# A change to a kernel

A Trainium2 kernel in raw Bass for eight cores. Each change is traced through the code before it is run; then its result is given, and at the end why.

## The inputs

The reference program's inputs, by name, type and shape, before any split over the cores:

~~~text
L0_attn_x: float32 [8, 4096, 1024]
L0_attn_W: float32 [1024, 1024]
L0_attn_b: float32 [1024]
L0_ffn_w1: float32 [4096, 1024]
L0_ffn_b1: float32 [4096]
L0_ffn_w2: float32 [1024, 4096]
L0_ffn_b2: float32 [1024]
L1_attn_Wk: float32 [1024, 1024]
L1_attn_Wv: float32 [1024, 1024]
L1_attn_Wo: float32 [1024, 1024]
L1_attn_freqs: float32 [1024]
L1_ffn_W_in: float32 [2040, 1024]
L1_ffn_b_in: float32 [2040]
L1_ffn_W_out: float32 [1024, 2040]
~~~

## The kernel

This version passes the check below. Parts that the changes do not touch are left out, as marked.

~~~python
import contextlib
import math
import numpy as np
import ml_dtypes
import concourse.bass as bass
import concourse.mybir as mybir
from concourse.bass_utils import run_bass_kernel_spmd
F32 = mybir.dt.float32
BF16 = mybir.dt.bfloat16
I32 = mybir.dt.int32
F8 = mybir.dt.float8e4
AF = mybir.ActivationFunctionType
ALU = mybir.AluOpType
AX = mybir.AxisListType
D = 1024
T = 4096
NKT = 8
NTT = 32
NCH = 8
TREE_DEPTH = 7
TREE_PAR = 8
N_NODES = 255
N_INNER = 127
NTILE = 2 * TREE_PAR
TWO_PI = 6.283185307179586
C1 = float(np.float32(6.28125))
C2 = float(np.float32(TWO_PI - 6.28125))
C3 = float(np.float32(TWO_PI - 6.28125 - float(np.float32(TWO_PI - 6.28125))))
INV2PI = float(np.float32(1.0 / TWO_PI))
HALF_PI = float(np.float32(math.pi / 2))
PI_F = float(np.float32(math.pi))
TWOPI_F = float(np.float32(TWO_PI))
# ... lines 33 to 35 left out
def _tree_slots():
    src = np.full(NTILE * 128, -1, dtype=np.int64)
# ... lines 38 to 43 left out
def _tree_paths():
    inner = np.zeros((128, 128), dtype=np.float32)
    leaf = np.zeros((128, 128), dtype=np.float32)
    need = np.zeros((128, 2), dtype=np.float32)
    for n in range(N_NODES):
        c, mat, col, which = n, inner, n, 0
        if n >= N_INNER:
            mat, col, which = leaf, n - N_INNER, 1
# ... lines 52 to 115 left out
        self.nc, self.es, self.block = nc, es, block
# ... lines 117 to 119 left out
def barrier(ctx):
    bl = ctx.block
    ctx.bars += 1
    n = ctx.bars
    def meet(me):
        def prog(eng):
            eng.nop().then_inc(ctx.bar[me], 1)
            for other in range(5):
                if other != me:
                    eng.wait_ge(ctx.bar[other], n)
        return prog
    bl.sync(meet(0))
    bl.tensor(meet(1))
    bl.vector(meet(2))
    bl.scalar(meet(3))
    bl.gpsimd(meet(4))
# ... lines 136 to 152 left out
def stage_attn(ctx, x_dram, xn_dram, e_dram, x1p_dram):
    nc, bl, es = ctx.nc, ctx.block, ctx.es
    base = (nc.sbuf_base + 31) // 32 * 32
    K = 1024
    def at(name, cols, dtype, off):
        return nc.alloc_sbuf_tensor_at("at_" + name, [128, cols], dtype, offset=base + off)
# ... lines 159 to 162 left out
    xn = at("xn", 2 * D, BF16, 160 * K)
# ... lines 164 to 172 left out
    ident = at("ident", 128, BF16, 198 * K + 2304)
# ... lines 174 to 189 left out
    def sem(name):
        return es.enter_context(nc.semaphore("at_" + name))
    es_ps = contextlib.ExitStack()
    pfe = [es_ps.enter_context(nc.psum_tensor("at_fe%d" % b, [128, 1024], F32)) for b in range(2)]
    ptx = [es_ps.enter_context(nc.psum_tensor("at_tx%d" % b, [128, 512], F32)) for b in range(2)]
    ptf = [es_ps.enter_context(nc.psum_tensor("at_tf%d" % b, [128, 512], F32)) for b in range(2)]
# ... lines 196 to 209 left out
    pe_mr, pe_t, pe_z, pe_c = sem("pe_mr"), sem("pe_t"), sem("pe_z"), sem("pe_c")
    act_sq, act_fe, act_tf = sem("act_sq"), sem("act_fe"), sem("act_tf")
    act_mr, act_x = sem("act_mr"), sem("act_x")
    dve_st, dve_ag, dve_rs, dve_n, dve_tx = sem("dve_st"), sem("dve_ag"), sem("dve_rs"), sem("dve_n"), sem("dve_tx")
    dve_mx, dve_cm, dve_ct, dve_nm, dve_dg = sem("dve_mx"), sem("dve_cm"), sem("dve_ct"), sem("dve_nm"), sem("dve_dg")
    dve_sub, dve_te, dve_z, dve_zr = sem("dve_sub"), sem("dve_te"), sem("dve_z"), sem("dve_zr")
    dve_inv, dve_o, dve_1 = sem("dve_inv"), sem("dve_o"), sem("dve_1")
    gp_0, gp_band, gp_b = sem("gp_0"), sem("gp_band"), sem("gp_b")
    N_C = 5
    n_half = 2 * _sb(7, 7) + 2
    def bands(a, b, r):
        lo = (4 * a + r) * 128 - 9 - 512 * b
        c0, c1 = max(lo, 0), min(lo + 146, 512)
# ... lines 223 to 314 left out
    def pe_prog(tensor):
        def turn_x(i):
# ... lines 317 to 319 left out
            dst = ptx[i % 2].bitcast(BF16)
# ... lines 321 to 324 left out
        def turn_f(i):
# ... lines 326 to 328 left out
            dst = ptf[i % 2].bitcast(BF16)
# ... lines 330 to 347 left out
        def turn_a(s, pos, h):
# ... lines 349 to 356 left out
            dst = ptx[u % 2].bitcast(BF16)
# ... lines 358 to 449 left out
    def act_prog(scalar):
# ... lines 451 to 474 left out
        def weigh(s, pos):
            g = 8 * s + pos
            t, turned = FILL[s][pos]
            if turned:
# ... lines 479 to 488 left out
                for r in range(4):
                    ins = scalar.activation(out=a16[:, (ri % 2) * 2048 + r * 512:(ri % 2) * 2048 + (r + 1) * 512],
                                            in_=ein[g % 3][:, r * 512:(r + 1) * 512], func=AF.Exp,
                                            bias=nm[:, 4 * s + r:4 * s + r + 1],
# ... lines 493 to 508 left out
        for q in range(NCH):
            for j in range(NKT):
                u = use_f(q, j)
                scalar.wait_ge(pe_f, 8 * q + j + 1)
                scalar.activation(out=fC[:, q * 4096 + j * 512:q * 4096 + (j + 1) * 512], in_=bank(u), func=AF.Identity,
                                  bias=bcol[:, j:j + 1]).then_inc(act_fe, 1)
# ... lines 515 to 533 left out
    def dve_prog(vector):
# ... lines 535 to 719 left out
        for s in range(NCH):
# ... lines 721 to 731 left out
            for _, kind, n in sorted(order):
                if kind == 1:
                    rows(4 * s + n)
                elif s + 1 < NCH:
                    item(s + 1, n)
                    after(s + 1, n - 1)
            if s + 1 < NCH:
                after(s + 1, 7)
# ... lines 740 to 749 stand in the diff
    sw2 = at("sw2", NTT * 1024, F8, 32 * K)
    wst = at("wst", 4 * 4096, BF16, 64 * K)
    xc = at("xc", 2 * NKT * 512, BF16, 128 * K)
    hC = at("hC", NTT * 512, BF16, 144 * K)
    xo = at("xo", 4 * D, F32, 176 * K)
    a2 = at("a2", D, F32, 192 * K)
    xnb = at("xnb", 2 * D, BF16, 196 * K)
    xs = at("xs", 2 * D, BF16, 200 * K)
    ident = at("ident", 128, BF16, 204 * K)
    ones = at("ones", 128, F32, 204 * K + 256)
# ... lines 760 to 766 left out
    def sem(name):
        return es.enter_context(nc.semaphore("ff_" + name))
    es_ps = contextlib.ExitStack()
    ph = [es_ps.enter_context(nc.psum_tensor("ff_ph%d" % b, [128, 512], F32)) for b in range(2)]
    pt = [es_ps.enter_context(nc.psum_tensor("ff_pt%d" % b, [128, 512], F32)) for b in range(2)]
    po = [es_ps.enter_context(nc.psum_tensor("ff_po%d" % b, [128, 1024], F32)) for b in range(2)]
# ... lines 773 to 777 left out
    st_x = [sem("st_x%d" % b) for b in range(4)]
    st_n = [sem("st_n%d" % b) for b in range(2)]
    pe_a, pe_h, pe_o, pe_t = sem("pe_a"), sem("pe_h"), sem("pe_o"), sem("pe_t")
    act_s, act_h = sem("act_s"), sem("act_h")
    dve_0, dve_1, dve_2, dve_a1, dve_a2 = sem("dve_0"), sem("dve_1"), sem("dve_2"), sem("dve_a1"), sem("dve_a2")
    dve_o, dve_x, dve_b, dve_g = sem("dve_o"), sem("dve_x"), sem("dve_b"), sem("dve_g")
    dve_p, dve_i, dve_n, dve_t, act_q = sem("dve_p"), sem("dve_i"), sem("dve_n"), sem("dve_t"), sem("act_q")
    xn_src = xn_dram.rearrange("p (k t) -> p k t", k=NKT)
    xn1_out = xn1_dram.rearrange("p (k t) -> p k t", k=NKT)
    def sync_prog(sync):
        d = ctx.t
        def load_xc(q):
            sync.dma_start(out=xc[:, (q % 2) * 4096:(q % 2 + 1) * 4096].rearrange("p (k t) -> p k t", k=NKT),
# ... lines 791 to 796 stand in the diff
        load_xc(1)
        for i in range(4):
            load_x(i)
        for i in range(NTT + 2):
            if i >= 2:
                j = i - 2
                sync.wait_ge(dve_t, j + 1)
                sync.dma_start(out=xn1_out[:, :, j * 128:(j + 1) * 128],
                               in_=xs[:, (j % 2) * D:(j % 2 + 1) * D].rearrange("p (k t) -> p k t", k=NKT)).then_inc(st_n[j % 2], 16)
                if j + 4 < NTT:
# ... lines 807 to 821 stand in the diff
        for c in range(16):
            if c >= 4:
                gpsimd.wait_ge(act_s, c - 3)
            w = wst[:, (c % 4) * 4096:(c % 4 + 1) * 4096]
            if c < 8:
                gpsimd.dma_start(out=w.rearrange("p (k n) -> p k n", k=NKT),
                                 in_=d["d_w1T"].rearrange("(k p) n -> p k n", p=128)[:, :, c * 512:(c + 1) * 512]).then_inc(ld_w1[c], 16)
# ... lines 829 to 834 stand in the diff
            tensor.wait_ge(dve_n, i + 1)
            if i >= 2:
                tensor.wait_ge(dve_t, i - 1)
            else:
                tensor.wait_ge(dve_a2, 1)
            dst = pt[i % 2].bitcast(BF16)
            for k in range(NKT):
                ins = tensor.transpose(dst[:, k * 128:(k + 1) * 128],
                                       xnb[:, (i % 2) * D + k * 128:(i % 2) * D + (k + 1) * 128], ident[:])
            ins.then_inc(pe_t, 1)
        tensor.wait_ge(dve_0, 1)
        tensor.wait_ge(ld_c, 32)
        for q in range(NCH):
# ... lines 848 to 867 left out
            for s in range(4):
                i = 4 * q + s
                if i >= 2:
                    tensor.wait_ge(dve_o, i - 1)
                for n in range(2):
                    for j in range(NTT):
                        if s == 0 and n == 0:
                            if q == 0 and j % 4 == 0:
                                tensor.wait_ge(act_s, 8 + j // 4 + 1)
                            if j == 0 or j >= NTT - 2:
                                tensor.wait_ge(act_h, NTT * q + max(j + 1, NTT - 2))
                        ins = tensor.matmul(po[i % 2][:, n * 512:(n + 1) * 512],
                                            hC[:, j * 512 + s * 128:j * 512 + (s + 1) * 128],
                                            sw2[:, j * 1024 + n * 512:j * 1024 + (n + 1) * 512],
                                            start=(j == 0), stop=(j == NTT - 1))
                    if s == 0 and n == 0 and q:
                        turn(i - 1)
                ins.then_inc(pe_o, 1)
                if i == 0:
                    tensor.wait_ge(dve_2, 8)
                    tensor.wait_ge(dve_a1, 8)
                    for n in range(2):
                        ins = tensor.matmul(pt[n][:], ones[:], sum2[:, n * 512:(n + 1) * 512], start=True, stop=True)
# ... lines 891 to 897 stand in the diff
            scalar.wait_ge(ld_w1[c], 16)
            scalar.wait_ge(dve_1, c + 1)
            scalar.activation(out=sw1[:].rearrange("p (k n) -> p k n", k=NKT)[:, :, c * 512:(c + 1) * 512],
                              in_=wst[:, (c % 4) * 4096:(c % 4 + 1) * 4096].rearrange("p (k n) -> p k n", k=NKT), func=AF.Sign, saturate=False).then_inc(act_s, 1)
        def gelu(q, j):
            r = NTT * q + j
            scalar.wait_ge(pe_h, r + 1)
            if q == 0 and j % 4 == 0:
                scalar.wait_ge(dve_a1, j // 4 + 1)
            if q and j == 0:
                scalar.wait_ge(pe_o, 4 * q)
            scalar.activation(out=hC[:, j * 512:(j + 1) * 512], in_=ph[r % 2][:], func=AF.Gelu,
                              scale=a1[:, j:j + 1], bias=b1[:, j:j + 1]).then_inc(act_h, 1)
        def root(i):
# ... lines 912 to 917 stand in the diff
        for c in range(8):
            if c + 1 < 8:
                sign1(c + 1)
            for j in range(4):
                gelu(0, 4 * c + j)
        for c in range(8):
            scalar.wait_ge(ld_w2[c], 16)
            scalar.wait_ge(dve_2, c + 1)
            scalar.activation(out=sw2[:, c * 4096:(c + 1) * 4096], in_=wst[:, (c % 4) * 4096:(c % 4 + 1) * 4096], func=AF.Sign, saturate=False).then_inc(act_s, 1)
        for q in range(NCH):
            if q:
# ... lines 929 to 934 stand in the diff
    bl.scalar(act_prog)
    def dve_prog(vector):
        def size1(c):
            vector.wait_ge(ld_w1[c], 16)
            if c >= 2:
                vector.wait_ge(pe_a, c - 1)
            vector.tensor_reduce(out=sum1[:, (c % 2) * 512:(c % 2 + 1) * 512],
                                 in_=wst[:, (c % 4) * 4096:(c % 4 + 1) * 4096].rearrange("p (k n) -> p n k", k=NKT),
                                 op=ALU.add, axis=AX.X, apply_absolute_value=True).then_inc(dve_1, 1)
        def alpha1(c):
            vector.wait_ge(pe_a, c + 1)
            vector.tensor_scalar(out=a1[:, 4 * c:4 * c + 4], in0=pt[0][:, 0:4], scalar1=1.0 / D, scalar2=None,
                                 op0=ALU.mult).then_inc(dve_a1, 1)
        def size2(c):
            vector.wait_ge(ld_w2[c], 16)
            w = wst[:, (c % 4) * 4096:(c % 4 + 1) * 4096].rearrange("p (j n) -> p n j", j=4)
            if c == 0:
                vector.tensor_reduce(out=sum2[:], in_=w, op=ALU.add, axis=AX.X, apply_absolute_value=True).then_inc(dve_2, 1)
            else:
                vector.wait_ge(dve_2, c)
                vector.tensor_reduce(out=a2[:], in_=w, op=ALU.add, axis=AX.X, apply_absolute_value=True).then_inc(dve_p, 1)
# ... lines 956 to 971 left out
        def keep(i):
            vector.wait_ge(pe_t, i + 1)
            if i >= 2:
                vector.wait_ge(st_n[i % 2], 16 * (i // 2))
            vector.tensor_copy(out=xs[:, (i % 2) * D:(i % 2 + 1) * D], in_=pt[i % 2].bitcast(BF16)[:]).then_inc(dve_t, 1)
        def normalize(i):
            x = xo[:, (i % 4) * D:(i % 4 + 1) * D]
            c = st[:, (i % 2) * 16:(i % 2 + 1) * 16]
            vector.wait_ge(act_q, i + 1)
            vector.reciprocal(out=c[:, 15:16], in_=c[:, 14:15]).then_inc(dve_i, 1)
            vector.wait_ge(dve_i, i + 1)
            if i >= 2:
# ... lines 984 to 994 stand in the diff
            if i and i % 4 == 0:
                keep(i - 1)
            elif i % 4 >= 2:
                keep(i - 2)
# ... lines 999 to 1001 left out
            vector.tensor_add(out=x, in0=po[i % 2][:], in1=x).then_inc(dve_o, 1)
            vector.wait_ge(dve_o, i + 1)
            vector.bn_stats(out=c[:, 0:6], in_=x[:, 0:512])
            vector.bn_stats(out=c[:, 6:12], in_=x[:, 512:1024]).then_inc(dve_x, 1)
            vector.wait_ge(dve_x, i + 1)
            vector.bn_aggr(out=c[:, 12:14], in_=c[:, 0:12]).then_inc(dve_b, 1)
            if i % 4 != 3 or i == NTT - 1:
# ... lines 1009 to 1075 stand in the diff
        sync.dma_start(
            out=xn[:, b * NKT * 512:(b + 1) * NKT * 512].rearrange("p (k t) -> p k t", k=NKT),
# ... lines 1078 to 1097 stand in the diff
                sync.wait_ge(dve_ev, i + 1)
                sync.dma_start(out=out_dram[i * 128:(i + 1) * 128, :], in_=xo[:, s * D:(s + 1) * D]).then_inc(st_out[s], 16)
            if q + 1 < NCH:
                for s in range(4):
                    i = 4 * (q + 1) + s
                    sync.wait_ge(st_out[s], 16 * (q + 1))
                    sync.dma_start(out=xo[:, s * D:(s + 1) * D], in_=x1_dram[i * 128:(i + 1) * 128, :]).then_inc(ld_x1[s], 16)
        for s in range(4):
# ... lines 1106 to 1123 stand in the diff
                n = 4 * q + h
                pe_, qe_ = ends[:, 0, :, 511], ends[:, 1, :, 511]
                cl, sl = rot[:, 2 * h:2 * h + 2], rot[:, 8 + 2 * h:8 + 2 * h + 2]
                gpsimd.wait_ge(dve_s, 4 * n + 4)
                if n == 0:
                    gpsimd.wait_ge(act_t, 9)
                if n:
                    gpsimd.wait_ge(gp_c, n)
                gpsimd.tensor_mul(out=cprod[:, 0:2], in0=pe_, in1=cl).then_inc(gp_x, 1)
                gpsimd.tensor_mul(out=cprod[:, 2:4], in0=qe_, in1=sl).then_inc(gp_x, 1)
                gpsimd.tensor_mul(out=cprod[:, 4:6], in0=qe_, in1=cl).then_inc(gp_x, 1)
                gpsimd.tensor_mul(out=cprod[:, 6:8], in0=pe_, in1=sl).then_inc(gp_x, 1)
                gpsimd.wait_ge(gp_x, 5 * n + 4)
                gpsimd.tensor_add(out=carry[:, 2 * h:2 * h + 2], in0=cprod[:, 0:2], in1=cprod[:, 2:4]).then_inc(gp_x, 1)
                gpsimd.tensor_sub(out=carry[:, 8 + 2 * h:8 + 2 * h + 2], in0=cprod[:, 4:6], in1=cprod[:, 6:8]).then_inc(gp_c, 1)
    bl.gpsimd(pool_prog)
    def pe_prog(tensor):
        def v_tiles(q):
            tensor.wait_ge(ld_xn[q % 2], 16 * (q // 2 + 1))
            if q == 0:
                tensor.wait_ge(ld_wv, 16)
            x0 = (q % 2) * NKT * 512
            for k in range(NKT):
                if k >= 4:
# ... lines 1148 to 1158 stand in the diff
            for p in range(TREE_PAR):
                for half in range(2):
                    j = 2 * p + half
                    if q == 0 and j % 4 == 0:
                        tensor.wait_ge(ld_win[j // 4], 16)
                    if j >= 4:
                        tensor.wait_ge(act_s, NTILE * q + j - 3)
                    else:
                        tensor.wait_ge(act_v, 8 * q + 4 + j + 1)
                    for c in range(NKT):
                        ins = tensor.matmul(ps[j % 4][:], win[:, c * 2048 + j * 128:c * 2048 + (j + 1) * 128],
                                            xn[:, x0 + c * 512:x0 + (c + 1) * 512], start=(c == 0), stop=(c == NKT - 1))
                    ins.then_inc(pe_l, 1)
                tensor.wait_ge(dve_dec, 8 * q + p + 1)
                for half in range(2):
                    if p:
# ... lines 1175 to 1180 stand in the diff
                v_tiles(q + 1)
# ... lines 1182 to 1187 stand in the diff
                if i >= 2:
                    tensor.wait_ge(dve_ev, i - 1)
                dst = po if s % 2 == 0 else pm
                for n in range(2):
                    for j in range(NTILE):
                        tensor.matmul(dst[:, n * 512:(n + 1) * 512],
                                      msk[:, j * 512 + s * 128:j * 512 + (s + 1) * 128],
                                      wout[:, j * 1024 + n * 512:j * 1024 + (n + 1) * 512], start=(j == 0), stop=False)
                    if s == 0 and n == 0:
                        tensor.wait_ge(dve_r, 4 * (q + 1))
                    r0 = (q % 2) * NKT * 512
                    for k in range(NKT):
                        ins = tensor.matmul(dst[:, n * 512:(n + 1) * 512],
                                            rr[:, r0 + k * 512 + s * 128:r0 + k * 512 + (s + 1) * 128],
                                            wo[:, k * 1024 + n * 512:k * 1024 + (n + 1) * 512], start=False, stop=(k == NKT - 1))
# ... lines 1203 to 1224 stand in the diff
                if q and k % 2 == 0:
                    scalar.wait_ge(dve_q, 4 * (q - 1) + k // 2 + 1)
                scalar.copy(out=vv[:, k * 512:(k + 1) * 512], in_=ps[k % 4][:]).then_inc(act_v, 1)
        v_evict(0)
        for q in range(NCH):
            for j in range(NTILE):
                if j % 2 == 0:
                    scalar.wait_ge(dve_dec, 8 * q + j // 2 + 1)
                else:
                    scalar.wait_ge(pe_l, NTILE * q + j + 1)
                if j >= 4:
# ... lines 1236 to 1312 stand in the diff
            vector.wait_ge(ld_x1[s], 16 * (i // 4 + 1))
            vector.tensor_add(out=xo[:, s * D:(s + 1) * D], in0=(po if s % 2 == 0 else pm)[:],
                              in1=xo[:, s * D:(s + 1) * D]).then_inc(dve_ev, 1)
        def masks(q, p):
            for half in range(2):
                j = 2 * p + half
                vector.wait_ge(pe_m, NTILE * q + j + 1)
                vector.wait_ge(act_s, NTILE * q + j + 1)
# ... lines 1321 to 1328 stand in the diff
                if p >= 2:
                    vector.wait_ge(pe_m, NTILE * q + 2 * (p - 2) + 2)
                elif q:
                    vector.wait_ge(pe_m, NTILE * (q - 1) + 2 * (6 + p) + 2)
                j = 2 * p
                vector.tensor_scalar(out=dec[:, (p % 2) * 512:(p % 2 + 1) * 512], in0=ps[j % 4][:],
# ... lines 1335 to 1341 stand in the diff
                if h:
                    evict(4 * q + h - 1)
            evict(4 * q + 3)
    bl.vector(dve_prog)
IN_NAMES = ["Wn", "w1T", "w2T", "WvT", "WoT", "WinT", "WoutT", "ident", "identf", "eps_col", "b_col", "b1_col", "fr_col",
            "band", "b2_row", "iota512_row", "paths", "need", "halfpi", "bin_col"]
# ... lines 1348 to 1354 left out
def build():
    nc = bass.Bass("TRN2", target_bir_lowering=False)
    es = contextlib.ExitStack()
    with es:
        dram = {}
        for nm in IN_NAMES:
            shape, dt = CONST_SPECS[nm]
            dram["d_" + nm] = nc.dram_tensor(nm, shape, dt, kind="ExternalInput").ap()
        dram["d_x"] = nc.dram_tensor("x", [T, D], F32, kind="ExternalInput").ap()
        for nm, (shape, dt) in HBM_T.items():
            dram["d_" + nm] = nc.dram_tensor(nm, shape, dt, kind="Internal").ap()
        dram["d_out"] = nc.dram_tensor("out", [T, D], F32, kind="ExternalOutput").ap()
        block = es.enter_context(nc.Block())
        ctx = Ctx(nc, es, block)
# ... lines 1369 to 1376 stand in the diff
def kernel(**inputs):
    common, per_core = host_prep(inputs)
    if not _BUILT:
        _BUILT.append(build())
# ... lines 1381 to 1383 left out
~~~

## The check

Each version is built for the chip and then run in the instruction-level simulator with its race detector on. The run must end, and the outputs must be finite and agree with the reference within bounds. A version can fail by a data race, a semaphore race, a deadlock, NaN or inf, wrong values, a read of memory that it has not written, or a refusal by the build. The simulator fills memory that was never written with NaN and refuses most reads of bytes that still belong to an earlier tile.

## Change 1, to the kernel above

~~~diff
--- before.py
+++ after.py
@@ -740,10 +740,56 @@
             rows(4 * s + 3)
     bl.vector(dve_prog)
     es_ps.close()
+def place_fg(ctx):
+    nc, es = ctx.nc, ctx.es
+    base = (nc.sbuf_base + 31) // 32 * 32
+    K = 1024
+    t = {}
+    def at(name, cols, dtype, off):
+        t[name] = nc.alloc_sbuf_tensor_at("fg_" + name, [128, cols], dtype, offset=base + off)
+    at("wout", NTILE * 1024, BF16, 0)
+    at("wo", NKT * 1024, BF16, 32 * K)
+    at("msk", NTILE * 512, BF16, 48 * K)
+    at("win", NKT * NTILE * 128, BF16, 64 * K)
+    at("wv", NKT * 1024, BF16, 96 * K)
+    at("cosu", NKT * 512, BF16, 112 * K)
+    at("sinu", NKT * 512, BF16, 120 * K)
+    at("xn", 2 * NKT * 512, BF16, 128 * K)
+    at("rr", 2 * NKT * 512, BF16, 144 * K)
+    at("vv", NKT * 512, BF16, 160 * K)
+    at("sums", 2 * 1024, F32, 168 * K)
+    at("xo", 4 * D, F32, 176 * K)
+    at("prod", 2 * 1024, BF16, 192 * K)
+    at("acts", 4 * 512, BF16, 196 * K)
+    at("dec", 2 * 512, BF16, 200 * K)
+    at("ang", 2048, F32, 64 * K)
+    at("turn", 2048, F32, 72 * K)
+    at("turni", 2048, I32, 80 * K)
+    at("iota", 512, F32, 88 * K)
+    off = 205 * K + 256
+    for name, cols, dtype, size in (("ones", 512, BF16, 2), ("paths", 256, BF16, 2), ("binc", NTILE, F32, 4),
+                                    ("carry", 16, F32, 4), ("rot", 16, F32, 4), ("need", 2, F32, 4), ("freq", NKT, F32, 4),
+                                    ("cprod", 8, F32, 4), ("halfpi", 1, F32, 4), ("small", 40, F32, 4),
+                                    ("smalli", 8, I32, 4)):
+        at(name, cols, dtype, off)
+        off += (cols * size + 31) // 32 * 32
+    assert base + off <= nc.sbuf_usable_end - 32
+    sems = {}
+    for name in ("ld_const", "ld_iota", "ld_wv", "ld_wo", "ld_wout", "ld_win0", "ld_win1", "ld_win2", "ld_win3", "ld_xn0", "ld_xn1",
+                 "act_t", "dve_t", "dve_chain"):
+        sems[name] = es.enter_context(nc.semaphore("fg_" + name))
+    ctx.fg, ctx.fg_sem = t, sems
 def stage_ffn(ctx, xn_dram, x1p_dram, x1_dram, xn1_dram):
     nc, bl, es = ctx.nc, ctx.block, ctx.es
     base = (nc.sbuf_base + 31) // 32 * 32
     K = 1024
+    fg, fg_sem = ctx.fg, ctx.fg_sem
+    fg_wv, fg_win, fg_wout, fg_wo, fg_xn = fg["wv"], fg["win"], fg["wout"], fg["wo"], fg["xn"]
+    cosu, sinu, ang, turn_, turni, iota = fg["cosu"], fg["sinu"], fg["ang"], fg["turn"], fg["turni"], fg["iota"]
+    freq, halfpi, rot, small, smalli, fg_ones = fg["freq"], fg["halfpi"], fg["rot"], fg["small"], fg["smalli"], fg["ones"]
+    fg_const, fg_iota, fg_t, fg_act, fg_chain = (fg_sem["ld_const"], fg_sem["ld_iota"], fg_sem["dve_t"], fg_sem["act_t"],
+                                                 fg_sem["dve_chain"])
+    fg_ldxn = [fg_sem["ld_xn0"], fg_sem["ld_xn1"]]
     def at(name, cols, dtype, off):
         return nc.alloc_sbuf_tensor_at("ff_" + name, [128, cols], dtype, offset=base + off)
     sw1 = at("sw1", NKT * T, F8, 0)
@@ -791,6 +837,11 @@
                            in_=xn_src[:, :, q * 512:(q + 1) * 512]).then_inc(ld_xc[q % 2], 16)
         def load_x(i):
             sync.dma_start(out=xo[:, (i % 4) * D:(i % 4 + 1) * D], in_=x1p_dram[i * 128:(i + 1) * 128, :]).then_inc(ld_x[i % 4], 16)
+        def load_xn1(q):
+            for b in range(2):
+                sync.wait_ge(st_n[b], 16 * 2 * (q + 1))
+            sync.dma_start(out=fg_xn[:, q * 4096:(q + 1) * 4096].rearrange("p (k t) -> p k t", k=NKT),
+                           in_=xn1_out[:, :, q * 512:(q + 1) * 512]).then_inc(fg_ldxn[q], 16)
         load_xc(0)
         sync.dma_start(out=ident[:], in_=d["d_ident"]).then_inc(ld_c, 16)
         sync.dma_start(out=b1[:], in_=d["d_b1_col"]).then_inc(ld_c, 16)
@@ -807,15 +858,25 @@
                     sync.wait_ge(st_x[j % 4], 16 * (j // 4 + 1))
                     load_x(j + 4)
             if i < NTT:
+                if i == 1:
+                    sync.dma_start(out=freq[:], in_=d["d_fr_col"]).then_inc(fg_const, 16)
+                    sync.dma_start(out=halfpi[:], in_=d["d_halfpi"]).then_inc(fg_const, 16)
+                    sync.dma_start(out=fg["binc"][:], in_=d["d_bin_col"]).then_inc(fg_const, 16)
+                    sync.dma_start(out=fg["paths"][:], in_=d["d_paths"]).then_inc(fg_const, 16)
+                    sync.dma_start(out=fg["need"][:], in_=d["d_need"]).then_inc(fg_const, 16)
+                    sync.wait_ge(act_s, 16)
+                    sync.dma_start(out=iota[:], in_=d["d_iota512_row"][0:1, :].partition_broadcast(128)).then_inc(fg_iota, 16)
                 if i % 4 == 0 and 1 <= i // 4 < NCH - 1:
                     sync.wait_ge(pe_h, NTT * (i // 4))
                     load_xc(i // 4 + 1)
+                if i == 4 * (NCH - 1):
+                    sync.wait_ge(pe_h, NTT * (NCH - 1))
+                    load_xn1(0)
                 sync.wait_ge(dve_x, i + 1)
                 sync.dma_start(out=x1_dram[i * 128:(i + 1) * 128, :], in_=xo[:, (i % 4) * D:(i % 4 + 1) * D]).then_inc(st_x[i % 4], 16)
-        for b in range(4):
-            sync.wait_ge(st_x[b], 16 * NCH)
-        for b in range(2):
-            sync.wait_ge(st_n[b], 16 * NTT // 2)
+                if i == 4 * (NCH - 1):
+                    sync.wait_ge(pe_h, NTT * NCH)
+                    load_xn1(1)
     bl.sync(sync_prog)
     def pool_prog(gpsimd):
         d = ctx.t
@@ -829,6 +890,20 @@
             else:
                 gpsimd.dma_start(out=w.rearrange("p (j n) -> p j n", j=4),
                                  in_=d["d_w2T"].rearrange("(j p) n -> p j n", p=128)[:, 4 * c - 32:4 * c - 28, :]).then_inc(ld_w2[c - 8], 16)
+        gpsimd.wait_ge(act_s, 16)
+        gpsimd.dma_start(out=fg_wv[:].rearrange("p (k n) -> p k n", k=NKT),
+                         in_=d["d_WvT"].rearrange("(k p) n -> p k n", p=128)).then_inc(fg_sem["ld_wv"], 16)
+        gpsimd.wait_ge(fg_act, 9)
+        for g in range(4):
+            gpsimd.dma_start(
+                out=fg_win[:].rearrange("p (k n) -> p k n", k=NKT)[:, :, g * 512:(g + 1) * 512],
+                in_=d["d_WinT"].rearrange("(k p) n -> p k n", p=128)[:, :, g * 512:(g + 1) * 512]).then_inc(fg_sem["ld_win%d" % g], 16)
+        gpsimd.wait_ge(pe_h, NTT * NCH)
+        gpsimd.dma_start(out=fg_wout[:].rearrange("p (k n) -> p k n", k=NTILE),
+                         in_=d["d_WoutT"].rearrange("(k p) n -> p k n", p=128)).then_inc(fg_sem["ld_wout"], 16)
+        gpsimd.wait_ge(pe_o, NTT)
+        gpsimd.dma_start(out=fg_wo[:].rearrange("p (k n) -> p k n", k=NKT),
+                         in_=d["d_WoT"].rearrange("(k p) n -> p k n", p=128)).then_inc(fg_sem["ld_wo"], 16)
     bl.gpsimd(pool_prog)
     def pe_prog(tensor):
         def turn(i):
@@ -891,7 +966,6 @@
                     ins.then_inc(pe_a, 1)
                 if s:
                     turn(i - 1)
-        turn(NTT - 1)
     bl.tensor(pe_prog)
     def act_prog(scalar):
         def sign1(c):
@@ -912,6 +986,21 @@
             c = st[:, (i % 2) * 16:(i % 2 + 1) * 16]
             scalar.wait_ge(dve_b, i + 1)
             scalar.activation(out=c[:, 14:15], in_=c[:, 13:14], func=AF.Sqrt, bias=epsc[:, 0:1]).then_inc(act_q, 1)
+        def table(h):
+            c = slice(h * 2048, (h + 1) * 2048)
+            scalar.wait_ge(fg_t, 1 + h)
+            scalar.activation(out=sinu[:, c], in_=ang[:], func=AF.Sin).then_inc(fg_act, 1)
+            scalar.wait_ge(fg_act, 3 * h + 1)
+            scalar.activation(out=ang[:], in_=ang[:], func=AF.Abs).then_inc(fg_act, 1)
+            scalar.wait_ge(fg_act, 3 * h + 2)
+            scalar.activation(out=cosu[:, c], in_=ang[:], func=AF.Sin, scale=-1.0, bias=halfpi[:, 0:1]).then_inc(fg_act, 1)
+        def table_ends():
+            scalar.wait_ge(fg_t, 3)
+            scalar.activation(out=rot[:, 8:16], in_=small[:, 0:8], func=AF.Sin).then_inc(fg_act, 1)
+            scalar.activation(out=small[:, 8:16], in_=small[:, 0:8], func=AF.Abs).then_inc(fg_act, 1)
+            scalar.wait_ge(fg_act, 8)
+            scalar.activation(out=rot[:, 0:8], in_=small[:, 8:16], func=AF.Sin, scale=-1.0,
+                              bias=halfpi[:, 0:1]).then_inc(fg_act, 1)
         scalar.wait_ge(ld_c, 32)
         scalar.wait_ge(dve_0, 2)
         sign1(0)
@@ -929,6 +1018,12 @@
                 for j in range(NTT):
                     gelu(q, j)
                 root(4 * q - 1)
+            if q == 1:
+                scalar.wait_ge(fg_const, 16 * 5)
+            if 1 <= q <= 2:
+                table(q - 1)
+            if q == 2:
+                table_ends()
             for s in range(3):
                 root(4 * q + s)
         root(NTT - 1)
@@ -984,11 +1079,53 @@
                 vector.wait_ge(pe_t, i - 1)
             vector.tensor_scalar(out=xnb[:, (i % 2) * D:(i % 2 + 1) * D], in0=x, scalar1=c[:, 12:13],
                                  scalar2=c[:, 15:16], op0=ALU.subtract, op1=ALU.mult).then_inc(dve_n, 1)
+        n_t = 0
+        def link(ins):
+            nonlocal n_t
+            n_t += 1
+            ins.then_inc(fg_chain, 1)
+        def angles(th, kf, ki):
+            link(vector.tensor_scalar(out=kf, in0=th, scalar1=INV2PI, scalar2=None, op0=ALU.mult))
+            vector.wait_ge(fg_chain, n_t)
+            link(vector.tensor_copy(out=ki, in_=kf))
+            vector.wait_ge(fg_chain, n_t)
+            link(vector.tensor_copy(out=kf, in_=ki))
+            for c in (C1, C2):
+                vector.wait_ge(fg_chain, n_t)
+                link(vector.scalar_tensor_tensor(out=th, in0=kf, scalar=-c, in1=th, op0=ALU.mult, op1=ALU.add))
+            for lim, op, step in ((PI_F, ALU.is_gt, -TWOPI_F), (-PI_F, ALU.is_lt, TWOPI_F)):
+                vector.wait_ge(fg_chain, n_t)
+                link(vector.tensor_scalar(out=kf, in0=th, scalar1=lim, scalar2=None, op0=op))
+                vector.wait_ge(fg_chain, n_t)
+                link(vector.scalar_tensor_tensor(out=th, in0=kf, scalar=step, in1=th, op0=ALU.mult, op1=ALU.add))
+            vector.wait_ge(fg_chain, n_t)
+            vector.tensor_scalar(out=th, in0=th, scalar1=-PI_F, scalar2=PI_F, op0=ALU.max, op1=ALU.min).then_inc(fg_t, 1)
+        def table(h):
+            if h == 0:
+                link(vector.memset(fg_ones[:], 1.0))
+                vector.wait_ge(fg_const, 16 * 5)
+                vector.wait_ge(fg_iota, 16)
+            else:
+                vector.wait_ge(fg_act, 3 * h)
+            for k in range(4):
+                link(vector.tensor_scalar(out=ang[:, k * 512:(k + 1) * 512], in0=iota[:],
+                                          scalar1=freq[:, 4 * h + k:4 * h + k + 1], scalar2=None, op0=ALU.mult))
+            vector.wait_ge(fg_chain, n_t)
+            angles(ang[:], turn_[:], turni[:])
+        def table_ends():
+            link(vector.tensor_scalar(out=small[:, 0:8], in0=freq[:], scalar1=512.0, scalar2=None, op0=ALU.mult))
+            vector.wait_ge(fg_chain, n_t)
+            angles(small[:, 0:8], small[:, 16:24], smalli[:])
         for i in range(NTT):
             x = xo[:, (i % 4) * D:(i % 4 + 1) * D]
             c = st[:, (i % 2) * 16:(i % 2 + 1) * 16]
             if i and i % 4 == 0:
                 normalize(i - 1)
+            if i == 4:
+                table(0)
+            elif i == 8:
+                table(1)
+                table_ends()
             vector.wait_ge(pe_o, i + 1)
             if i == 0:
                 vector.wait_ge(dve_a2, 1)
@@ -1009,67 +1146,38 @@
                 normalize(i)
             if i % 4 == 3:
                 keep(i - 1)
-        keep(NTT - 1)
     bl.vector(dve_prog)
     es_ps.close()
+    ctx.ff = dict(xnb=xnb, xs=xs, pt1=pt[1], ident=ident, st_n=st_n, st_x=st_x, pe_o=pe_o, pe_t=pe_t, dve_o=dve_o, dve_n=dve_n,
+                  dve_t=dve_t)
 def stage_fg(ctx, xn1_dram, x1_dram, out_dram):
-    nc, bl = ctx.nc, ctx.block
-    base = nc.sbuf_base
-    place = {}
-    def at(name, cols, dtype, nbytes):
-        off = place.get("_end", base)
-        off = (off + 31) // 32 * 32
-        place["_end"] = off + nbytes * cols
-        return nc.alloc_sbuf_tensor_at("fg_" + name, [128, cols], dtype, offset=off)
-    wv = at("wv", NKT * 1024, BF16, 2)
-    wo = at("wo", NKT * 1024, BF16, 2)
-    win = at("win", NKT * NTILE * 128, BF16, 2)
-    wout = at("wout", NTILE * 1024, BF16, 2)
-    xn = at("xn", 2 * NKT * 512, BF16, 2)
-    cosu = at("cosu", NKT * 512, BF16, 2)
-    sinu = at("sinu", NKT * 512, BF16, 2)
-    vv = at("vv", NKT * 512, BF16, 2)
-    prod = at("prod", 2 * 1024, BF16, 2)
-    sums = at("sums", 2 * 1024, F32, 4)
-    acts = at("acts", 4 * 512, BF16, 2)
-    dec = at("dec", 2 * 512, BF16, 2)
-    paths = at("paths", 256, BF16, 2)
-    need = at("need", 2, F32, 4)
-    binc = at("binc", NTILE, F32, 4)
-    freq = at("freq", NKT, F32, 4)
-    ones = at("ones", 512, BF16, 2)
-    carry = at("carry", 16, F32, 4)
-    rot = at("rot", 16, F32, 4)
-    cprod = at("cprod", 8, F32, 4)
-    halfpi = at("halfpi", 1, F32, 4)
-    small = at("small", 40, F32, 4)
-    smalli = at("smalli", 8, I32, 4)
-    scratch = (place["_end"] + 31) // 32 * 32
-    msk = at("msk", NTILE * 512, BF16, 2)
-    rr = at("rr", 2 * NKT * 512, BF16, 2)
-    xo = at("xo", 4 * D, F32, 4)
-    ang = nc.alloc_sbuf_tensor_at("fg_ang", [128, 4096], F32, offset=scratch)
-    turn = nc.alloc_sbuf_tensor_at("fg_turn", [128, 2048], F32, offset=scratch + 16384)
-    turni = nc.alloc_sbuf_tensor_at("fg_turni", [128, 2048], I32, offset=scratch + 24576)
-    iota = nc.alloc_sbuf_tensor_at("fg_iota", [128, 512], F32, offset=scratch + 32768)
-    assert place["_end"] <= nc.sbuf_usable_end - 32, place["_end"]
-    es = ctx.es
+    nc, bl, es = ctx.nc, ctx.block, ctx.es
+    fg, fg_sem, ff = ctx.fg, ctx.fg_sem, ctx.ff
+    wv, wo, win, wout, xn = fg["wv"], fg["wo"], fg["win"], fg["wout"], fg["xn"]
+    cosu, sinu, vv, prod, sums = fg["cosu"], fg["sinu"], fg["vv"], fg["prod"], fg["sums"]
+    acts, dec, paths, need, binc = fg["acts"], fg["dec"], fg["paths"], fg["need"], fg["binc"]
+    ones, carry, rot, cprod = fg["ones"], fg["carry"], fg["rot"], fg["cprod"]
+    msk, rr, xo = fg["msk"], fg["rr"], fg["xo"]
     def sem(name):
         return es.enter_context(nc.semaphore("fg_" + name))
-    ps = [es.enter_context(nc.psum_tensor("fg_ps%d" % b, [128, 512], F32)) for b in range(4)]
+    ps0 = es.enter_context(nc.psum_tensor("fg_ps0", [128, 512], F32))
+    ps1 = es.enter_context(nc.psum_tensor("fg_ps1", [128, 512], F32))
     pm = es.enter_context(nc.psum_tensor("fg_pm", [128, 1024], F32))
+    ps2 = es.enter_context(nc.psum_tensor("fg_ps2", [128, 512], F32))
+    ps3 = es.enter_context(nc.psum_tensor("fg_ps3", [128, 512], F32))
     po = es.enter_context(nc.psum_tensor("fg_po", [128, 1024], F32))
-    ld_const, ld_wv, ld_wo, ld_wout = sem("ld_const"), sem("ld_wv"), sem("ld_wo"), sem("ld_wout")
-    ld_win = [sem("ld_win%d" % g) for g in range(4)]
-    ld_xn = [sem("ld_xn%d" % b) for b in range(2)]
+    ps = [ps0, ps1, ps2, ps3]
+    ld_const, ld_wv, ld_wo, ld_wout = fg_sem["ld_const"], fg_sem["ld_wv"], fg_sem["ld_wo"], fg_sem["ld_wout"]
+    ld_win = [fg_sem["ld_win%d" % g] for g in range(4)]
+    ld_xn = [fg_sem["ld_xn%d" % b] for b in range(2)]
     ld_x1 = [sem("ld_x1%d" % b) for b in range(4)]
     st_out = [sem("st_out%d" % b) for b in range(4)]
     pe_l, pe_m, pe_v, pe_o = sem("pe_l"), sem("pe_m"), sem("pe_v"), sem("pe_o")
-    act_s, act_v, act_t = sem("act_s"), sem("act_v"), sem("act_t")
-    dve_t, dve_dec, dve_msk, dve_ev = sem("dve_t"), sem("dve_dec"), sem("dve_msk"), sem("dve_ev")
+    act_s, act_v, act_t = sem("act_s"), sem("act_v"), fg_sem["act_t"]
+    dve_dec, dve_msk, dve_ev = sem("dve_dec"), sem("dve_msk"), sem("dve_ev")
     dve_p, dve_q, dve_s, dve_m, dve_r = sem("dve_p"), sem("dve_q"), sem("dve_s"), sem("dve_m"), sem("dve_r")
     gp_c, gp_x, gp_0 = sem("gp_c"), sem("gp_x"), sem("gp_0")
-    N_CONST = 6
+    N_CONST = 5
     xn_src = xn1_dram.rearrange("p (k t) -> p k t", k=NKT)
     def load_xn(sync, q):
         b = q % 2
@@ -1078,20 +1186,18 @@
             in_=xn_src[:, :, q * 512:(q + 1) * 512]).then_inc(ld_xn[b], 16)
     def sync_prog(sync):
         d = ctx.t
-        sync.dma_start(out=freq[:], in_=d["d_fr_col"]).then_inc(ld_const, 16)
-        sync.dma_start(out=iota[:], in_=d["d_iota512_row"][0:1, :].partition_broadcast(128)).then_inc(ld_const, 16)
-        sync.dma_start(out=binc[:], in_=d["d_bin_col"]).then_inc(ld_const, 16)
-        sync.dma_start(out=paths[:], in_=d["d_paths"]).then_inc(ld_const, 16)
-        sync.dma_start(out=need[:], in_=d["d_need"]).then_inc(ld_const, 16)
-        sync.dma_start(out=halfpi[:], in_=d["d_halfpi"]).then_inc(ld_const, 16)
-        load_xn(sync, 0)
-        load_xn(sync, 1)
-        sync.wait_ge(act_t, 9)
         for i in range(4):
+            sync.wait_ge(ff["st_x"][i], 16 * NCH)
             sync.dma_start(out=xo[:, i * D:(i + 1) * D], in_=x1_dram[i * 128:(i + 1) * 128, :]).then_inc(ld_x1[i], 16)
+        last = NTT - 1
+        sync.wait_ge(ff["dve_t"], NTT)
+        sync.dma_start(out=xn1_dram.rearrange("p (k t) -> p k t", k=NKT)[:, :, last * 128:(last + 1) * 128],
+                       in_=ff["xs"][:, D:2 * D].rearrange("p (k t) -> p k t", k=NKT)).then_inc(ff["st_n"][1], 16)
         for q in range(NCH):
             if 1 <= q < NCH - 1:
                 sync.wait_ge(pe_l, NTILE * q)
+                for b in range(2):
+                    sync.wait_ge(ff["st_n"][b], 16 * 2 * (q + 2))
                 load_xn(sync, q + 1)
             for s in range(4):
                 i = 4 * q + s
@@ -1106,18 +1212,7 @@
             sync.wait_ge(st_out[s], 16 * NCH)
     bl.sync(sync_prog)
     def pool_prog(gpsimd):
-        d = ctx.t
         gpsimd.memset(carry[:], 0.0).then_inc(gp_0, 1)
-        gpsimd.dma_start(out=wv[:].rearrange("p (k n) -> p k n", k=NKT),
-                         in_=d["d_WvT"].rearrange("(k p) n -> p k n", p=128)).then_inc(ld_wv, 16)
-        for g in range(4):
-            gpsimd.dma_start(
-                out=win[:].rearrange("p (k n) -> p k n", k=NKT)[:, :, g * 512:(g + 1) * 512],
-                in_=d["d_WinT"].rearrange("(k p) n -> p k n", p=128)[:, :, g * 512:(g + 1) * 512]).then_inc(ld_win[g], 16)
-        gpsimd.dma_start(out=wout[:].rearrange("p (k n) -> p k n", k=NTILE),
-                         in_=d["d_WoutT"].rearrange("(k p) n -> p k n", p=128)).then_inc(ld_wout, 16)
-        gpsimd.dma_start(out=wo[:].rearrange("p (k n) -> p k n", k=NKT),
-                         in_=d["d_WoT"].rearrange("(k p) n -> p k n", p=128)).then_inc(ld_wo, 16)
         ends = sums[:].rearrange("p (s k t) -> p s k t", s=2, k=2)
         for q in range(NCH - 1):
             for h in range(4):
@@ -1148,11 +1243,19 @@
                     tensor.wait_ge(act_v, 8 * q + k - 3)
                 elif q:
                     tensor.wait_ge(act_s, NTILE * (q - 1) + 12 + k + 1)
+                elif k == 2:
+                    tensor.wait_ge(ff["dve_o"], NTT - 1)
                 for c in range(NKT):
                     ins = tensor.matmul(ps[k % 4][:], wv[:, c * 1024 + k * 128:c * 1024 + (k + 1) * 128],
                                         xn[:, x0 + c * 512:x0 + (c + 1) * 512], start=(c == 0), stop=(c == NKT - 1))
                 ins.then_inc(pe_v, 1)
         v_tiles(0)
+        tensor.wait_ge(ff["dve_n"], NTT)
+        tensor.wait_ge(ff["dve_t"], NTT - 2)
+        dst = ff["pt1"].bitcast(BF16)
+        for k in range(NKT):
+            ins = tensor.transpose(dst[:, k * 128:(k + 1) * 128], ff["xnb"][:, D + k * 128:D + (k + 1) * 128], ff["ident"][:])
+        ins.then_inc(ff["pe_t"], 1)
         tensor.wait_ge(ld_const, 16 * N_CONST)
         for q in range(NCH):
             x0 = (q % 2) * NKT * 512
@@ -1175,6 +1278,8 @@
                         tensor.wait_ge(dve_msk, NTILE * q + 2 * (p - 1) + half + 1)
                     elif q:
                         tensor.wait_ge(dve_ev, 4 * q)
+                    else:
+                        tensor.wait_ge(ff["dve_t"], NTT)
                     tensor.matmul(pm[:, half * 512:(half + 1) * 512], paths[:, half * 128:(half + 1) * 128],
                                   dec[:, (p % 2) * 512:(p % 2 + 1) * 512], start=True, stop=True).then_inc(pe_m, 1)
             if q + 1 < NCH:
@@ -1182,6 +1287,7 @@
             if q == 0:
                 tensor.wait_ge(ld_wout, 16)
                 tensor.wait_ge(ld_wo, 16)
+                tensor.wait_ge(ff["dve_o"], NTT)
             tensor.wait_ge(dve_msk, NTILE * (q + 1))
             for s in range(4):
                 i = 4 * q + s
@@ -1203,22 +1309,6 @@
                 ins.then_inc(pe_o, 1)
     bl.tensor(pe_prog)
     def act_prog(scalar):
-        for h in range(2):
-            a = ang[:, h * 2048:(h + 1) * 2048]
-            scalar.wait_ge(dve_t, 1 + h)
-            scalar.activation(out=sinu[:, h * 2048:(h + 1) * 2048], in_=a, func=AF.Sin).then_inc(act_t, 1)
-            scalar.wait_ge(act_t, 3 * h + 1)
-            scalar.activation(out=a, in_=a, func=AF.Abs).then_inc(act_t, 1)
-            scalar.wait_ge(act_t, 3 * h + 2)
-            if h == 0:
-                scalar.wait_ge(ld_const, 16 * N_CONST)
-            scalar.activation(out=cosu[:, h * 2048:(h + 1) * 2048], in_=a, func=AF.Sin, scale=-1.0,
-                              bias=halfpi[:, 0:1]).then_inc(act_t, 1)
-        scalar.wait_ge(dve_t, 3)
-        scalar.activation(out=rot[:, 8:16], in_=small[:, 0:8], func=AF.Sin).then_inc(act_t, 1)
-        scalar.activation(out=small[:, 8:16], in_=small[:, 0:8], func=AF.Abs).then_inc(act_t, 1)
-        scalar.wait_ge(act_t, 8)
-        scalar.activation(out=rot[:, 0:8], in_=small[:, 8:16], func=AF.Sin, scale=-1.0, bias=halfpi[:, 0:1]).then_inc(act_t, 1)
         def v_evict(q):
             for k in range(NKT):
                 scalar.wait_ge(pe_v, 8 * q + k + 1)
@@ -1236,77 +1326,54 @@
                     scalar.wait_ge(dve_msk, NTILE * q + j - 3)
                 elif q:
                     scalar.wait_ge(dve_msk, NTILE * (q - 1) + 12 + j + 1)
+                else:
+                    scalar.wait_ge(ff["pe_t"], NTT)
                 scalar.activation(out=acts[:, (j % 4) * 512:(j % 4 + 1) * 512], in_=ps[j % 4][:], func=AF.Silu,
                                   bias=binc[:, j:j + 1]).then_inc(act_s, 1)
             if q + 1 < NCH:
                 v_evict(q + 1)
     bl.scalar(act_prog)
     def dve_prog(vector):
-        n_t = 0
-        chain = sem("dve_chain")
-        def link(ins):
-            nonlocal n_t
-            n_t += 1
-            ins.then_inc(chain, 1)
-        def angles(th, kf, ki):
-            link(vector.tensor_scalar(out=kf, in0=th, scalar1=INV2PI, scalar2=None, op0=ALU.mult))
-            vector.wait_ge(chain, n_t)
-            link(vector.tensor_copy(out=ki, in_=kf))
-            vector.wait_ge(chain, n_t)
-            link(vector.tensor_copy(out=kf, in_=ki))
-            for c in (C1, C2):
-                vector.wait_ge(chain, n_t)
-                link(vector.scalar_tensor_tensor(out=th, in0=kf, scalar=-c, in1=th, op0=ALU.mult, op1=ALU.add))
-            for lim, op, step in ((PI_F, ALU.is_gt, -TWOPI_F), (-PI_F, ALU.is_lt, TWOPI_F)):
-                vector.wait_ge(chain, n_t)
-                link(vector.tensor_scalar(out=kf, in0=th, scalar1=lim, scalar2=None, op0=op))
-                vector.wait_ge(chain, n_t)
-                link(vector.scalar_tensor_tensor(out=th, in0=kf, scalar=step, in1=th, op0=ALU.mult, op1=ALU.add))
-            vector.wait_ge(chain, n_t)
-            vector.tensor_scalar(out=th, in0=th, scalar1=-PI_F, scalar2=PI_F, op0=ALU.max, op1=ALU.min).then_inc(dve_t, 1)
-        link(vector.memset(ones[:], 1.0))
-        vector.wait_ge(ld_const, 16 * N_CONST)
-        for h in range(2):
-            for k in range(4):
-                link(vector.tensor_scalar(out=ang[:, h * 2048 + k * 512:h * 2048 + (k + 1) * 512], in0=iota[:],
-                                          scalar1=freq[:, 4 * h + k:4 * h + k + 1], scalar2=None, op0=ALU.mult))
-            vector.wait_ge(chain, n_t)
-            angles(ang[:, h * 2048:(h + 1) * 2048], turn[:], turni[:])
-        link(vector.tensor_scalar(out=small[:, 0:8], in0=freq[:], scalar1=512.0, scalar2=None, op0=ALU.mult))
-        vector.wait_ge(chain, n_t)
-        angles(small[:, 0:8], small[:, 16:24], smalli[:])
-        vector.wait_ge(act_t, 9)
-        def rotor(q, h):
+        def rotor_turn(q, h):
+            n = 4 * q + h
+            c0 = h * 1024
+            vector.wait_ge(act_v, 8 * q + 2 * h + 2)
+            if n:
+                vector.wait_ge(dve_r, n)
+            vector.tensor_mul(out=prod[:, 0:1024], in0=vv[:, c0:c0 + 1024], in1=cosu[:, c0:c0 + 1024]).then_inc(dve_p, 1)
+            vector.tensor_mul(out=prod[:, 1024:2048], in0=vv[:, c0:c0 + 1024], in1=sinu[:, c0:c0 + 1024]).then_inc(dve_q, 1)
+        def rotor_sum(q, h, half):
+            n = 4 * q + h
+            if half == 0:
+                if n:
+                    vector.wait_ge(gp_c, min(n, 4 * (NCH - 1)))
+                else:
+                    vector.wait_ge(gp_0, 1)
+            src, dst = prod[:, half * 1024:(half + 1) * 1024], sums[:, half * 1024:(half + 1) * 1024]
+            vector.wait_ge(dve_p if half == 0 else dve_q, n + 1)
+            for k in range(2):
+                col = 8 * half + 2 * h + k
+                vector.tensor_tensor_scan(out=dst[:, k * 512:(k + 1) * 512], data0=ones[:],
+                                          data1=src[:, k * 512:(k + 1) * 512], initial=carry[:, col:col + 1],
+                                          op0=ALU.mult, op1=ALU.add).then_inc(dve_s, 1)
+        def rotor_back(q, h):
             n = 4 * q + h
             c0 = h * 1024
             pp, qq = prod[:, 0:1024], prod[:, 1024:2048]
-            ps_, qs_ = sums[:, 0:1024], sums[:, 1024:2048]
-            vector.wait_ge(act_v, 8 * q + 2 * h + 2)
-            if n:
-                vector.wait_ge(dve_r, n)
-            vector.tensor_mul(out=pp, in0=vv[:, c0:c0 + 1024], in1=cosu[:, c0:c0 + 1024]).then_inc(dve_p, 1)
-            vector.tensor_mul(out=qq, in0=vv[:, c0:c0 + 1024], in1=sinu[:, c0:c0 + 1024]).then_inc(dve_q, 1)
-            if n:
-                vector.wait_ge(gp_c, min(n, 4 * (NCH - 1)))
-            else:
-                vector.wait_ge(gp_0, 1)
-            for half in range(2):
-                src, dst = (pp, ps_) if half == 0 else (qq, qs_)
-                vector.wait_ge(dve_p if half == 0 else dve_q, n + 1)
-                for k in range(2):
-                    col = 8 * half + 2 * h + k
-                    vector.tensor_tensor_scan(out=dst[:, k * 512:(k + 1) * 512], data0=ones[:],
-                                              data1=src[:, k * 512:(k + 1) * 512], initial=carry[:, col:col + 1],
-                                              op0=ALU.mult, op1=ALU.add).then_inc(dve_s, 1)
             vector.wait_ge(dve_s, 4 * n + 2)
-            vector.tensor_mul(out=pp, in0=ps_, in1=cosu[:, c0:c0 + 1024]).then_inc(dve_m, 1)
+            vector.tensor_mul(out=pp, in0=sums[:, 0:1024], in1=cosu[:, c0:c0 + 1024]).then_inc(dve_m, 1)
             vector.wait_ge(dve_s, 4 * n + 4)
-            vector.tensor_mul(out=qq, in0=qs_, in1=sinu[:, c0:c0 + 1024]).then_inc(dve_m, 1)
+            vector.tensor_mul(out=qq, in0=sums[:, 1024:2048], in1=sinu[:, c0:c0 + 1024]).then_inc(dve_m, 1)
             r0 = (q % 2) * NKT * 512
             vector.wait_ge(dve_m, 2 * n + 2)
             if q >= 2:
                 vector.wait_ge(pe_o, 4 * (q - 1))
             vector.tensor_add(out=rr[:, r0 + c0:r0 + c0 + 1024], in0=pp, in1=qq).then_inc(dve_r, 1)
+        def rotor(q, h):
+            rotor_turn(q, h)
+            rotor_sum(q, h, 0)
+            rotor_sum(q, h, 1)
+            rotor_back(q, h)
         def evict(i):
             s = i % 4
             vector.wait_ge(pe_o, i + 1)
@@ -1321,8 +1388,12 @@
                 vector.scalar_tensor_tensor(out=msk[:, j * 512:(j + 1) * 512], in0=pm[:, half * 512:(half + 1) * 512],
                                             scalar=need[:, half:half + 1], in1=acts[:, (j % 4) * 512:(j % 4 + 1) * 512],
                                             op0=ALU.is_equal, op1=ALU.mult).then_inc(dve_msk, 1)
-        for h in range(4):
-            rotor(0, h)
+        vector.wait_ge(act_t, 9)
+        rotor(0, 0)
+        vector.wait_ge(ff["pe_t"], NTT)
+        vector.wait_ge(ff["st_n"][1], 16 * (NTT // 2 - 1))
+        vector.tensor_copy(out=ff["xs"][:, D:2 * D], in_=ff["pt1"].bitcast(BF16)[:]).then_inc(ff["dve_t"], 1)
+        vector.wait_ge(ff["st_n"][0], 16 * NTT // 2)
         for q in range(NCH):
             for p in range(TREE_PAR):
                 vector.wait_ge(pe_l, NTILE * q + 2 * p + 1)
@@ -1335,7 +1406,19 @@
                                      scalar1=binc[:, j:j + 1], scalar2=0.0, op0=ALU.add, op1=ALU.is_gt).then_inc(dve_dec, 1)
                 if p:
                     masks(q, p - 1)
+                if q == 0:
+                    if p == 1:
+                        rotor_turn(0, 1)
+                    elif p == 3:
+                        rotor_sum(0, 1, 0)
+                    elif p == 5:
+                        rotor_sum(0, 1, 1)
+                    elif p == 7:
+                        rotor_back(0, 1)
             masks(q, TREE_PAR - 1)
+            if q == 0:
+                rotor(0, 2)
+                rotor(0, 3)
             for h in range(4):
                 if q + 1 < NCH:
                     rotor(q + 1, h)
@@ -1369,8 +1452,8 @@
         ctx.t.update(dram)
         stage_attn(ctx, ctx.t["d_x"], ctx.t["d_xnC_h"], ctx.t["d_e_h"], ctx.t["d_x1p_h"])
         barrier(ctx)
+        place_fg(ctx)
         stage_ffn(ctx, ctx.t["d_xnC_h"], ctx.t["d_x1p_h"], ctx.t["d_x1_h"], ctx.t["d_xn1C_h"])
-        barrier(ctx)
         stage_fg(ctx, ctx.t["d_xn1C_h"], ctx.t["d_x1_h"], ctx.t["d_out"])
     return nc
 _BUILT = []
~~~

### Trace

1. The diff, hunk by hunk.
- `place_fg` pins the `fg_` tensors at fixed offsets over stage_ffn's memory and creates the shared semaphores.
- ffn `sync_prog`: `load_xn1(0)`, `load_xn1(1)`, the constant loads and iota at `i == 1`; the final `st_x` and `st_n` waits are removed.
- ffn `pool_prog`: wv, win, wout and wo are loaded early.
- ffn PE and DVE: `turn(NTT - 1)` and `keep(NTT - 1)` are removed; ACT and DVE gain `table` and `table_ends`.
- stage_fg: new PSUM order; sync stores tile 31 of xn1; PE transposes it after `v_tiles(0)`; DVE copies it after `rotor(0, 0)`; rotor 1 is split among the tree steps.
- `build`: the barrier between ffn and fg is removed.

2. Space. The small tensors take 1024+512+64+64+64+32+32+32+32+160+32 = 2048 bytes from 205K+256 = 210176, so they end at 212224. The 208 KiB limit is 212992, and the assert adds 32, which leaves 736 bytes for base. Base itself is not printed. The old layout ended near 204K. No printed line shows a refusal.

3. Can the tables deadlock or overwrite wst? Iota lies at 88K, in wst slot 3. Sync waits `act_s, 16` first. Each sign waits `dve_1` or `dve_2`, so both readers of wst are done. At `i == 1` sync has already passed `dve_x, 1`, which needs `pe_o` 1, which needs `act_s` up to 16, so nothing new blocks there. DVE at i=4 runs `normalize(3)` and then `table(0)`. ACT in q=1 runs `root(3)` and then `table(0)`, which waits `fg_t` 1. At i=8 DVE waits `fg_act` 3, given by ACT's q=1 table. The counts run 3, 6, 7, 8, 9, and the pool waits 9 before win overwrites ang, turn, turni and iota. DVE's last uses of those precede `fg_t` 2, which ACT's second table awaits. Closed.

4. Early weights and xn. wout (0 to 32K, over sw1) waits `pe_h` 256. wo (over sw2) waits `pe_o` 32. xn slot 0 over xc slot 0: `pe_h` 224 covers chunk 6, its last reader. Slot 1 waits `pe_h` 256, and the `dve_x, 29` wait in front of it already needs chunk 7 hidden. `load_xn1(0)` needs `st_n` 32 on each semaphore (tiles 0 to 3) and `load_xn1(1)` needs 64; both are long since issued. What else ffn keeps in the small area before 205K+256, and whether it keeps anything between 96K and 128K, is on left-out lines.

5. PSUM. In allocation order ph has banks 0 and 1, pt 2 and 3, po 4 to 7. The new ps0 and ps1 have 0 and 1, pm 2 and 3, ps2 and ps3 4 and 5, po 6 and 7. ps0 and ps1 follow gelu's reads, since PE waited `act_h` 256. ps2 waits `dve_o, NTT - 1` = 31, which covers tile 30 in po[0]. The last transpose into bank 3 waits `dve_t` 30 (tile 29's keep). pm waits `dve_t` 32, and fg's po waits `dve_o` 32. Each is covered by its own line.

6. SBUF overlays. acts lies over xnb: ACT waits `pe_t` 32 before its first acts write. dec (200K to 202K) is xs slot 0: DVE waits `st_n[0]` 256, which covers tile 30's store. prod lies over a2: the last use of a2 precedes DVE's `dve_o, i + 1` wait. sums and vv lie over hC: matmuls complete in program order, and the vv writes follow `pe_v`. These hold.

7. fg's xo slot 3 is loaded after only `st_x[3]` 128. Does `normalize(31)` still read slot 3 then? `st_x[3]` follows `dve_x` 32, which precedes that read, so the line alone does not order it. What sync passed before it must be read: the ffn loop is `for i in range(NTT + 2):` and no hunk touches it (hunk offsets 46 and then 51 account for exactly the five `load_xn1` lines). So i runs to 33.

8. Last trips of that loop. i=32: j=30, wait `dve_t` 31, given by `keep(30)` at DVE i=31. i=33: j=31, `sync.wait_ge(dve_t, j + 1)` = 32. That increment now comes from fg's DVE copy. Does it need anything later on sync? `rotor(0, 0)` needs `act_v`, `act_t` and `gp_0`; the transpose needs `dve_n` 32; the copy needs `st_n[1]` 240 (tile 29, stored at i=31). xn slot 0 was loaded at i=28. No cycle, so i=33 completes. `normalize(31)` is therefore ordered before the xo load, and step 7's doubt is settled by the leftover trip.

9. What does trip i=33 do next? It runs `sync.dma_start(out=xn1_out[:, :, j * 128:(j + 1) * 128], ...)` with j=31, from xs slot 1, `.then_inc(st_n[1], 16)`. Then fg's sync waits `st_x`, issues four loads, waits `dve_t, NTT` (already met) and issues another store: columns `last * 128` to `(last + 1) * 128` with last=31, from `xs[:, D:2 * D]`, again `.then_inc(ff["st_n"][1], 16)`. `xn1_dram` is the same tensor, `d_xn1C_h`. Tile 31 is stored twice.

10. Is the second store ordered after the first? Between them sync waits only on `st_x[0..3]` and `dve_t`, none of which the first store raises. The Trainium skill's DMA page says that two DMAs through one engine or queue are not ordered in their writes, and that only the full completion semaphore gives order. So two DMAs write the same 128 columns of DRAM with nothing between. The bytes are equal, so values would not show it, but the accesses race.

11. The count as well. st_n[1] now gets 17 increments of 16, ending at 272. Before `load_xn(sync, 7)` at q=6 the wait is 16*2*8 = 256, from 240 plus one store. That load also reads columns that the second store writes.

12. Remaining places. The split rotor keeps its order: `rotor_turn(0, 1)` waits `dve_r` 1, and `rotor_sum` waits `gp_c` 1, given by gpsimd after `dve_s` 4. `masks` interleaves on other buffers.

13. Weighing. Most overlays close. The unchanged `range(NTT + 2)` makes the moved store a duplicate on every schedule. The first thing met is two unordered DMA writes of xn1's last tile. The forecast is a data race.

Verdict before the run: it fails with a data race (chance of passing: 12 in 100).

### Result

The version failed with a data race.

~~~text
RaceCondition: Single-core race (core 0)
WRITE(xn1C_h) without proper synchronization with prior op WRITE(xn1C_h) that updates ff_st_n1 to 256, but this WRITE only waited on ff_st_n1 >= 240. Both are SDMA packets (numbered per (queue, engine) ring, over the whole run, in the order their producers registered them): prior is packets on HWDGE queue of SP (qSPDynamicHW) engines 0,1,2,3,4,5,6,7,8,9,10,11,12,13,14,15 (#222 on engine 0); current is packets on HWDGE queue of SP (qSPDynamicHW) engines 0,1,2,3,4,5,6,7,8,9,10,11,12,13,14,15 (#227 on engine 0): same ring (engine 0), but no packet from #222 up to (not including) #227 carries DMB  [cut]
Prior Instruction I-8993 :  SP DMACopy out=[dt.bfloat16@xn1C_h_set+3968:[[4096, 1024], [1, 1], [1, 128]]] in=[dt.bfloat16@ff_xs_8764_set+1024:[[2048, 128], [128, 8], [1, 128]]] queue=qSPDynamicHW mode=Copy oob_is_err=True cce_op=AluOpType.bypass single_packet=False ant_dge_precooked=False  update:S[ff_st_n1]+=16
Current Instruction I-15226 :  SP DMACopy out=[dt.bfloat16@xn1C_h_set+3968:[[4096, 1024], [1, 1], [1, 128]]] in=[dt.bfloat16@ff_xs_8764_set+1024:[[2048, 128], [128, 8], [1, 128]]] queue=qSPDynamicHW mode=Copy oob_is_err=True cce_op=AluOpType.bypass single_packet=False ant_dge_precooked=False  update:S[ff_st_n1]+=16
~~~

## Trying a fix

Steps 9 and 10 found it. I-8993 is the leftover trip i=33; I-15226 is stage_fg's copy, having waited only `ff_st_n1 >= 240`. Tile 31 needs one store. Dropping the added one also restores step 11's total of 256 and keeps step 8's ordering, unlike shortening the range alone.

~~~diff
--- before.py
+++ after.py
@@ -1190,8 +1190,4 @@
             sync.wait_ge(ff["st_x"][i], 16 * NCH)
             sync.dma_start(out=xo[:, i * D:(i + 1) * D], in_=x1_dram[i * 128:(i + 1) * 128, :]).then_inc(ld_x1[i], 16)
-        last = NTT - 1
-        sync.wait_ge(ff["dve_t"], NTT)
-        sync.dma_start(out=xn1_dram.rearrange("p (k t) -> p k t", k=NKT)[:, :, last * 128:(last + 1) * 128],
-                       in_=ff["xs"][:, D:2 * D].rearrange("p (k t) -> p k t", k=NKT)).then_inc(ff["st_n"][1], 16)
         for q in range(NCH):
             if 1 <= q < NCH - 1:
~~~

Trip i=33 still waits `dve_t` 32, stores tile 31 once and brings `st_n[1]` to exactly 256, which the q=6 load awaits. The same wait keeps the xo loads behind `normalize(31)`, and nothing that raises `dve_t` to 32 needs a later sync instruction. The main risk is a second fault hidden by the first, above all an overlay on tensors placed by left-out lines, such as `sum1` or `sum2`. Chance of passing: 77 in 100.

The patched version passed the check.

The run confirms that one store of tile 31 suffices; the patched version was not run on a chip. The patch cures the fault, adds no wait, and gives up only the store moved into `stage_fg`, with the already met `dve_t` wait in front of it. "unlike shortening the range alone" is false: `range(NTT + 1)`, the other place to mend, still waits for `keep(30)`, issued after `normalize(31)`. The four `x1` loads stay behind `dve_t` 32, as in the failing version.

## Why change 1 failed

The rule is on the Trainium skill's DMA page: two DMAs on one queue are not ordered in their writes, so a second write of the same bytes needs order behind the first one, such as a wait for its full count. Before the change the loop stored each tile once, and its end waits and the barrier came before stage_fg.

On a chip the two writes carry equal bytes, and xs slot 1 is not rewritten by any printed line afterwards. The version was not run on a chip.

The trace in hindsight. The forecast was right. Steps 9 and 10 decided it. The total of 272 in step 11 follows from 17 increments.

Step 8 hung the order of `normalize(31)` before the xo load on the trip i=33, which the patched version keeps. Trip i=32 already gives that order through `dve_t` 31, so it does not rest on the extra trip alone. Step 4 leaned on left-out lines, and step 2 on base, which is not printed.

To carry over. When a change moves the last trip of a loop into a later stage, check that the loop no longer does that trip's work, whether by its bound or by a condition; otherwise the transfer is issued twice and its semaphore is counted twice.
